# A change to a kernel

A Trainium2 kernel in raw Bass for eight cores. Each change is traced through the code before it is run; then its result is given, and at the end why.

## The inputs

From the reference program:

~~~python
kernel_name = 'mk_seq_postln_d2_jaxref_1024_09e852'
~~~

The reference program's inputs, by name, type and shape, before any split over the cores:

~~~text
L0_attn_x: float32 [8, 2048, 1024]
L0_attn_wq: float32 [1024, 256]
L0_attn_bq: float32 [256]
L0_attn_wqc: float32 [256, 896]
L0_attn_bqc: float32 [896]
L0_attn_wqr: float32 [1024, 128]
L0_attn_bqr: float32 [128]
L0_attn_wkv: float32 [1024, 256]
L0_attn_bkv: float32 [256]
L0_attn_wkr: float32 [1024, 128]
L0_attn_bkr: float32 [128]
L0_attn_wkc: float32 [256, 896]
L0_attn_bkc: float32 [896]
L0_attn_wv: float32 [256, 1024]
L0_attn_bv: float32 [1024]
L0_attn_wo: float32 [1024, 1024]
L0_attn_bo: float32 [1024]
L0_ffn_Wg: float32 [1024, 32]
L0_ffn_W1: float32 [32, 1024, 512]
L0_ffn_W2: float32 [32, 512, 1024]
L0_ffn_W3: float32 [32, 1024, 512]
L0_ffn_Ws1: float32 [1024, 1024]
L0_ffn_Ws2: float32 [1024, 1024]
L0_ffn_Ws3: float32 [1024, 1024]
L1_attn_wq: float32 [64, 1024]
L1_attn_wk: float32 [64, 1024]
L1_attn_wv: float32 [64, 1024]
L1_attn_wo: float32 [1024, 64]
L1_ffn_w_gate: int32 [3072, 1024]
L1_ffn_w_up: int32 [3072, 1024]
L1_ffn_w_down: int32 [1024, 3072]
~~~

## The kernel

This version passes the check below. Parts that the changes do not touch are left out, as marked.

~~~python
import math
import numpy as np
import ml_dtypes
import concourse.bass as bass
import concourse.mybir as mybir
from concourse.bass import IndirectOffsetOnAxis
from concourse.bass_utils import run_bass_kernel_spmd
F32 = mybir.dt.float32
BF16 = mybir.dt.bfloat16
I32 = mybir.dt.int32
U32 = mybir.dt.uint32
U8 = mybir.dt.uint8
AF = mybir.ActivationFunctionType
ALU = mybir.AluOpType
AX = mybir.AxisListType
# ... lines 16 to 26 left out
FIRST = [0]
for _c, _dd in UNITS:
    FIRST.append(FIRST[-1] + 4 * (_c + 1))
NSTEP = FIRST[-1]
STEP = []
for _u, (_c, _dd) in enumerate(UNITS):
    for _kb in range(4 * (_c + 1)):
        STEP.append((_u, _c, _dd, _kb))
MASKED = [0]
for _u, _c, _dd, _kb in STEP:
    MASKED.append(MASKED[-1] + (_kb >= 4 * _c))
NE = 5
PAIR_LAST = {FIRST[8 * _c + 8] // 2 - 1: _c for _c in range(NCH)}
SUMMED = [0]
for _p in range(NSTEP // 2):
    SUMMED.append(SUMMED[-1] + (_p not in PAIR_LAST))
SH0, SH1, FF0, NPASS = 0, 33, 34, 40
# ... lines 44 to 49 left out
SWI = [(SH0, c) for c in range(NCH)] + [(1 + e, None) for e in range(EXP)] \
# ... lines 51 to 55 left out
def source(p):
    if p in (SH0, SH1):
# ... lines 58 to 61 left out
def loads(p):
    if source(p)[0] in ("sh", "direct"):
        return [("wd", p, i) for i in range(6)]
    return [("wl", p)]
# ... lines 66 to 73 left out
def outproj_items(tt):
    out = []
    for hf in range(2):
        out += [([("op", tt, hf, i)], i == 3) for i in range(4)]
        out[-1][0].append(("oe", tt, hf))
    return out
def router_items(tt):
    return [([("tp", tt, 0, 0)], False), ([("tp", tt, 0, 1), ("te", tt, 0)], True),
            ([("tp", tt, 1, 0)], False), ([("tp", tt, 1, 1), ("te", tt, 1)], True),
            ([("rt", tt, 0), ("xt", tt)], False), ([("rt", tt, 1), ("rl", tt)], True),
            ([("rm", tt), ("re", tt)], True)]
def norm_one(c):
    ta, tb, tc, td = [4 * c + i for i in range(4)]
    op = {tt: outproj_items(tt) for tt in (ta, tb, tc, td)}
    rt = {tt: router_items(tt) for tt in (ta, tb, tc, td)}
    for i in range(3):
        op[tc][i][0].append(("L1", ta, i))
        rt[ta][2 * i][0].append(("L1", tc, i))
    op[tc][5][0].append(("L2", ta))
    op[tc][6][0].append(("L3", ta))
    op[td][2][0].append(("L2", tb))
    op[td][4][0].append(("L3", tb))
# ... lines 96 to 108 stand in the diff
    def put(g, *items):
        fixed.setdefault(g, []).extend(items)
    put(12, *[("N", 3, 0, h) for h in range(2)], ("NQ", 3))
    put(14, *[("N", 3, 1, h) for h in range(2)])
    put(15, ("NM", 3))
    put(3, ("B", 2))
    put(18, ("lwo",))
# ... lines 116 to 126 stand in the diff
    for c in range(NCH):
        e = FIRST[8 * c + 8]
        put(e + 2, ("SE", c), ("EV", 8 * c + 7))
        if c < 3:
            for i in range(4):
                put(e + 3 + i, ("RQ", c, i))
            put(e + 7, ("HL", c))
    queue, held, spread, credit = [], False, [], 0.0
    for g in range(NSTEP + 3):
        if g < NSTEP:
            seq.append(("S", g))
        if g >= 3:
            seq.append(("X", g - 3))
            if g % 2 == 0:
# ... lines 141 to 147 stand in the diff
            it = spread.pop(0)
            seq += [it, ("NO",) + it[1:]]
            if not spread:
                queue += norm_one(it[1])
        elif queue and (credit >= 1.0 or spread):
            items, closed = queue.pop(0)
            credit -= 1.0
            seq += items
            held = not closed
    for items, closed in queue:
        seq += items
def tail_steps(seq):
    def flat(slots):
        return [it for items, closed in slots for it in items]
    def gu(c, m):
        return [("gu", SH0, c, m)]
    def up(c, m):
        return [("up", SH0, c, m)]
    def dn(c, m):
        return [("dn", SH0, c, 2 * m), ("dn", SH0, c, 2 * m + 1)]
    def rows(tt):
        return [("tp", tt, 0, 0), ("tp", tt, 0, 1), ("te", tt, 0), ("tp", tt, 1, 0), ("tp", tt, 1, 1), ("te", tt, 1),
                ("xt", tt)]
    def logits(tt):
        return [("rt", tt, 0), ("rt", tt, 1), ("rl", tt)]
    def fold(tt):
        return [("rm", tt), ("re", tt)]
# ... lines 175 to 202 stand in the diff
def expert_steps(seq):
    late = loads(AFTER[0])
    for e in range(EXP):
        for m in range(4):
            seq.append(("eg", e, m))
            if e and m < 3:
                seq += [("ed", e - 1, 2 * m), ("ed", e - 1, 2 * m + 1), ("sc", 3 * (e - 1) + m)]
            if e + 1 < EXP and m < 3:
                b = 3 * (e + 1) + m
                seq.append(("tr", b))
                if b + NXG < NBLK:
                    seq.append(("gt", b + NXG))
            if e and m == 2:
                late += loads(AFTER[e]) if e in AFTER and AFTER[e] < FF0 else []
                if e == 27:
                    seq += [("lx2", c) for c in range(3)]
            take = 1 + m % 2
            seq += late[:take]
            late = late[take:]
    return late
def combine_steps(seq, late):
    for c in range(NCH):
        for m in range(4):
            seq.append(("gu", SH1, c, m))
# ... lines 227 to 231 left out
            else:
# ... lines 233 to 235 left out
                if (c, m) == (1, 1):
                    seq += late + loads(AFTER[31])
                if (c, m) == (2, 0):
                    seq += loads(AFTER[32])
    for tt in range(12, 16):
        combine_tile(seq, tt)
    seq += loads(AFTER[SH1])
    seq += [("Q", 0), ("M2b", 15), ("t2", 14), ("kv", 13), ("kv", 14), ("t2", 15), ("Q", 1), ("My", 15),
            ("kv", 15), ("en",), ("Q", 2), ("LM", 0), ("LM", 1), ("Q", 3)]
def combine_tile(seq, tt):
    for hf in range(2):
        seq.append(("dc", tt, hf))
        n = 2 * tt + hf + NYR
        if n < 32:
            seq.append(("yl", n))
    seq.append(("M2a", tt))
    if tt >= 1:
        seq.append(("M2b", tt - 1))
    if tt >= 2:
        seq.append(("t2", tt - 2))
    if tt >= 3:
        seq.append(("kv", tt - 3))
def last_steps(seq):
# ... lines 259 to 267 left out
    for i, (p, c) in enumerate(FFN_UNITS):
        for m in range(4):
            seq.append(("gu", p, c, m))
            tt = 4 * c + 4 + m
            if p == FF0 and c < 3:
                if m >= 2:
                    seq.append(("t3", tt - 2))
                seq += out(tt)
                if m:
                    seq.append(("N2b", tt - 1))
            if p == FF0 + 1 and c < 3:
                seq += [[("N2b", 4 * c + 7), ("t3", 4 * c + 6)], [("t3", 4 * c + 7)], [], []][m]
            if i:
                q, b = FFN_UNITS[i - 1]
                seq += [("dn", q, b, 2 * m), ("dn", q, b, 2 * m + 1)]
                if q == NPASS - 1:
                    seq.append(("Za", 4 * b + m))
                    if 4 * b + m:
                        seq.append(("Zb", 4 * b + m - 1))
                if m == 3 and b == 3 and q in AFTER:
                    seq += loads(AFTER[q])
    for t in range(4):
        seq += [("dn", NPASS - 1, 3, 2 * t), ("dn", NPASS - 1, 3, 2 * t + 1), ("Za", 12 + t), ("Zb", 11 + t)]
    seq.append(("Zb", 15))
def build_sequence():
    seq = []
    for c in range(NCH):
        seq += [("A", c, m) for m in (4, 5)] + [("RP", c, nm) for nm in "qk"] \
            + [("A", c, m) for m in range(4)] + [("G7", c)] + ([("B", c - 2)] if c >= 2 else [])
        if c + 2 < NCH:
            seq.append(("lx", c + 2))
        if c == 1:
            seq += [("cast", 0), ("cast", 1)]
        for j in range(8):
            seq.append(("V", c, j))
            if c and j % 2:
                seq.append(("N", c - 1, j // 4, j // 2 % 2))
        if c:
            seq += [("NQ", c - 1), ("NM", c - 1)]
        for i in range(14):
            seq.append(("C", c, i))
# ... lines 309 to 316 left out
class SelfSem:
# ... lines 318 to 321 left out
    def mark(self, instr):
        self.n += 1
        return instr.then_inc(self.handle, 1)
    def wait(self):
        self.eng.wait_ge(self.handle, self.n)
class Kern:
    def __init__(self):
# ... lines 329 to 351 left out
        din("diagsel", [128, 8]); din("ones", [128, 128])
# ... lines 353 to 374 left out
        self.diagsel = sb("diagsel_s", [128, 8], F32)
# ... lines 376 to 380 left out
        self.nr = sb("nr", [128, 8], F32)
        self.diag = sb("diag", [128, 8], F32)
        self.mhalf = sb("mhalf", [128, 1], F32)
# ... lines 384 to 402 left out
    def memory(self):
# ... lines 404 to 426 left out
        self.hot = [f(190464 + 1024 * i, 256).rearrange("p (s n) -> p s n", s=2) for i in range(2)]
# ... lines 428 to 467 left out
    def bank(self, slot, n=1):
        b = BANK[slot]
        return self.psum[:, b * 512:(b + n) * 512]
# ... lines 471 to 475 left out
    def use(self, key):
        slot, n = self.filled[key]
        return self["full_" + slot], n, self["free_" + slot], slot
    def stats(self, tt):
        return self.st[:, (tt % 4) * 24:(tt % 4) * 24 + 24]
def pass_end(p):
    if SH0 < p < SH1:
        return ("ed", p - 1, 5)
    return ("dc", 15, 1) if p == SH1 else ("dn", p, 3, 7)
# ... lines 485 to 490 left out
def wait_pass(K, eng, p):
    if BEFORE[p] is not None:
        full, n, free, slot = K.use(pass_end(BEFORE[p]))
# ... lines 494 to 498 left out
        full, n, free, slot = K.use(("op", 15, 1))
        eng.wait_ge(full, n)
    elif p == 3:
        eng.wait_ge(K["score"], NSTEP)
        full, n, free, slot = K.use(("gu", SH0, 2, 3))
# ... lines 504 to 509 left out
    slot = "b%d" % ((28 * c + order) % 6)
    n, free, full = K.take(slot, ("A", c, m))
# ... lines 512 to 523 left out
        full, n, evacuated, slot = K.use(("A", c, 1))
        t.wait_ge(evacuated, n)
    slot = "b%d" % ((28 * c + 6 + j) % 6)
    n, free, full = K.take(slot, ("V", c, j))
# ... lines 528 to 540 left out
        full, n, evacuated, slot = K.use(("A", c, 3))
        t.wait_ge(evacuated, n)
    slot = "b%d" % ((28 * c + 14 + i) % 6)
    n, free, full = K.take(slot, ("C", c, i))
# ... lines 545 to 551 left out
def pe_norms(K, t, c, w, h):
    slot = "f7" if c == 3 else fslot(w)
    if h == 0:
        n, free, full = K.take(slot, ("N", c, w))
# ... lines 556 to 565 left out
def pe_bound(K, t, c):
    n, free, full = K.take("f7", ("B", c))
    t.wait_ge(free, n)
    t.wait_ge(K["diag"], c + 1)
    t.matmul(K.bank("f7")[:, 0:8], K.ones, K.diag, start=True, stop=True).then_inc(full, 1)
def pe_score(K, t, g):
    u, c, dd, kb = STEP[g]
# ... lines 573 to 587 left out
    u, c, dd, kb = STEP[g]
# ... lines 589 to 602 left out
    u, c, dd, kb = STEP[2 * pair]
    if dd == 0 and kb == 0:
        n, free, full = K.take("f6", ("SM", c))
# ... lines 606 to 615 left out
def pe_broadcast(K, t, c, dd):
    slot = "f7" if c < 3 else fslot(dd)
    n, free, full = K.take(slot, ("BC", c, dd))
# ... lines 619 to 625 left out
def pe_outproj(K, t, tt, hf, i):
# ... lines 627 to 629 left out
    if r == 0 and hf == 0 and i == 0:
        for dd in (6, 7):
            full, n, normed, slot = K.use(("BC", c, dd))
            t.wait_ge(normed, n)
    slot = filler(tt, hf)
    if i == 0:
        n, free, full = K.take(slot, ("op", tt, hf))
# ... lines 637 to 646 left out
    slot = filler(tt, hf)
    if i == 0:
        n, free, full = K.take(slot, ("tp", tt, hf))
# ... lines 650 to 659 left out
    slot = filler(tt, tt)
    if i == 0:
        n, free, full = K.take(slot, ("rt", tt))
# ... lines 663 to 672 left out
def pe_table(K, t, j):
    c, i = j // 8, j % 8
    slot = filler(4 * c, 1)
    if i == 0:
        n, free, full = K.take(slot, ("tb", c))
        t.wait_ge(free, n)
    t.wait_ge(K["hot"], j + 1)
    for q in range(2):
        mm = t.matmul(K.bank(slot)[:, 0:192], K.hot[j % 2][:, q, :], K.val[j % 2][:, q, :, :],
# ... lines 682 to 684 left out
    slot = filler(tt, tt + 1)
    n, free, full = K.take(slot, ("rm", tt))
# ... lines 687 to 690 left out
def pe_prefix(K, t, c):
    slot = filler(4 * c, 0)
    n, free, full = K.take(slot, ("pf", c))
# ... lines 694 to 704 left out
    full, n, free, slot = K.use(("A", c, m))
# ... lines 706 to 712 left out
    full, n, free, slot = K.use(("C", c, i))
# ... lines 714 to 716 left out
    a.activation(dst, K.bank(slot), AF.Gelu, bias=b[:, m:m + 1]).then_inc(free, 1)
# ... lines 718 to 721 left out
def act_exp(K, a, g):
    u, c, dd, kb = STEP[g]
    a.wait_ge(K["score"], g + 1)
    if dd == 0 and kb == 0:
        full, n, copied, slot = K.use(("B", c))
# ... lines 727 to 736 left out
    a.activation(K.E[g % NE][:, :, 128 * j:512], ps[:, :, 128 * j:512], AF.Exp,
                 bias=K.negmb[:, c * 8 + dd:c * 8 + dd + 1], scale=0.125).then_inc(K["exp"], 1)
def act_route(K, a, c):
    a.wait_ge(K["rsub"], c + 1)
    a.activation(K.sub, K.sub, AF.Exp)
    a.activation(K.t4, K.t4, AF.Exp).then_inc(K["rexp"], 1)
def rsqrt_guess(K, v, own, x, half, r):
    bits = r.bitcast(I32)
    v.tensor_scalar(half, x, -0.5, None, ALU.mult)
    own.mark(v.tensor_scalar(bits, x.bitcast(I32), 1, None, ALU.arith_shift_right))
    own.wait()
    own.mark(v.tensor_scalar(bits, bits, -1.0, RSQRT_MAGIC, ALU.mult, ALU.add))
def rsqrt_steps(K, v, own, n, half, r, a):
    own.wait()
    for _ in range(n):
        own.mark(v.tensor_tensor(a, r, r, ALU.mult))
        own.wait()
        own.mark(v.tensor_tensor(a, a, half, ALU.mult))
# ... lines 755 to 763 stand in the diff
    if c == 0 and nm == "q":
        v.wait_ge(K["bias"], 16 * 4)
    if nm == "q":
        v.wait_ge(K["cs%d" % (c % 2)], 32 * (c // 2 + 1))
    v.wait_ge(full, n)
    if c:
        v.wait_ge(K["g7"], 2 * c)
    ps, sin, r, x = K.bank(slot), K.sin[c % 2], K.rot[nm], K.rope[nm]
    v.scalar_tensor_tensor(r[0:64, :], ps[64:128, :], K.bA[64:128, m:m + 1], sin[64:128, :], ALU.add, ALU.mult)
    v.scalar_tensor_tensor(r[64:128, :], ps[0:64, :], K.bA[0:64, m:m + 1], sin[0:64, :], ALU.add, ALU.mult)
    v.scalar_tensor_tensor(x, ps, K.bA[:, m:m + 1], K.cos[c % 2], ALU.add, ALU.mult).then_inc(free, 1)
    v.wait_ge(free, n)
    v.tensor_tensor(x, x, r, ALU.add).then_inc(K["roped"], 1)
def dve_value(K, v, c, j):
    tt, hf = 4 * c + j // 2, j % 2
    full, n, free, slot = K.use(("V", c, j))
    v.wait_ge(full, n)
    v.tensor_tensor(K.v[:, tt, 4 * hf:4 * hf + 4, :], K.bank(slot).rearrange("p (d n) -> p d n", d=4),
                    K.bv_b[:, hf * 512:(hf + 1) * 512].rearrange("p (d n) -> p d n", d=4),
                    ALU.add).then_inc(free, 1)
def dve_square(K, v, c, dd):
    if dd < 7:
        full, n, free, slot = K.use(("C", c, dd))
        v.wait_ge(free, n)
    else:
        v.wait_ge(K["g7"], 2 * c + 2)
    if c and dd == 0:
        full, n, free, slot = K.use(("N", c - 1, 1))
# ... lines 792 to 824 stand in the diff
    v.tensor_copy(K.negmb[:, c * 8:(c + 1) * 8], K.bank(slot)[:, 0:8]).then_inc(free, 1)
def dve_mask(K, v, g):
    u, c, dd, kb = STEP[g]
    j = kb - 4 * c
    e = K.E[g % NE][:, :, 128 * j:128 * j + 128]
    v.wait_ge(K["exp"], g + 1)
    v.tensor_tensor(e, e, K.tri.rearrange("p (i n) -> p i n", i=1).broadcast_to([128, 2, 128]),
                    ALU.mult).then_inc(K["msk"], 1)
def dve_evac(K, v, u):
    c, dd = UNITS[u]
    v.wait_ge(K["ctx"], FIRST[u + 1])
    if u >= 8:
        full, n, normed, slot = K.use(("BC", c - 1, dd))
        v.wait_ge(normed, n)
    v.tensor_copy(K.cx[:, dd, :], K.bank("d%d" % (4 + u % 2))).then_inc(K["cxe"], 1)
def dve_sums(K, v, c):
    full, n, free, slot = K.use(("SM", c))
    v.wait_ge(full, n)
# ... lines 843 to 850 left out
    v.tensor_tensor(rec[:, a:512], ps[0:64, a:512], rec[:, a:512], ALU.add).then_inc(free, 1)
def dve_recip(K, v, c, i):
    full, n, free, slot = K.use(("SM", c))
# ... lines 854 to 856 left out
def dve_split(K, v, own, c):
    v.wait_ge(K["rcp"], 4 * c + 4)
    if c:
        full, n, free, slot = K.use(("BC", c - 1, 7))
        v.wait_ge(full, n)
    own.mark(v.tensor_copy(K.hl[0:64, :], K.rec[:, :]))
    own.wait()
    v.tensor_tensor(K.hl[64:128, :], K.rec[:, :], K.hl[0:64, :], ALU.subtract).then_inc(K["hl"], 1)
def dve_norm(K, v, c, dd):
    full, n, free, slot = K.use(("BC", c, dd))
    v.wait_ge(full, n)
    v.wait_ge(K["cxe"], 8 * c + dd + 1)
    v.tensor_tensor(K.q[:, c, dd, :], K.cx[:, dd, :], K.bank(slot), ALU.mult).then_inc(free, 1)
def dve_bias(K, v, own):
    own.mark(v.memset(K.bo2, 0.0))
    own.wait()
    v.wait_ge(K["bo"], 16)
    own.mark(v.tensor_copy(K.bo2[0:1, :], K.bo_f))
    own.wait()
    v.tensor_tensor(K.bo2[32:33, :], K.bo_f, K.bo2[0:1, :], ALU.subtract).then_inc(K["bo2"], 1)
def dve_outproj(K, v, tt, hf):
    full, n, free, slot = K.use(("op", tt, hf))
# ... lines 879 to 882 left out
    v.tensor_tensor(y, y, K.bank(slot), ALU.add).then_inc(free, 1)
    v.wait_ge(free, n)
    v.bn_stats(K.stats(tt)[:, 6 * hf:6 * hf + 6], y).then_inc(K["st"], 1)
def dve_norm1_stats(K, v, own, tt, part):
    s = K.st[:, (tt % 4) * 24:(tt % 4) * 24 + 48].rearrange("p (t w) -> p t w", t=2)
    x, half, a, r = (s[:, :, i:i + 1] for i in (14, 15, 16, 17))
    own.wait()
    if part == 0:
# ... lines 891 to 893 left out
        own.mark(op)
        own.wait()
        own.mark(v.tensor_scalar(x, s[:, :, 13:14], LNEPS, None, ALU.add))
        own.wait()
        rsqrt_guess(K, v, own, x, half, r)
    if part == 1:
        rsqrt_steps(K, v, own, 2, half, r, a)
    if part == 2:
        rsqrt_steps(K, v, own, 1, half, r, a)
        own.mark(v.scalar_tensor_tensor(s[:, :, 18:19], s[:, :, 12:13], -1.0, r, ALU.mult, ALU.mult))
def dve_norm1_row(K, v, own, tt):
    s = K.stats(tt)
    own.wait()
    if tt >= 2:
        v.wait_ge(K["xn%d" % (tt % 2)], 16 * (tt // 2))
    v.tensor_scalar(K.xb[tt % 2], K.y[:, tt, :], s[:, 17:18], s[:, 18:19], ALU.mult, ALU.add).then_inc(K["xb1"], 1)
def dve_norm1_y(K, v, own, tt):
# ... lines 911 to 913 left out
    else:
        own.wait()
    y = K.y[:, tt, :]
    v.tensor_scalar(y, y, s[:, 17:18], s[:, 18:19], ALU.mult, ALU.add).then_inc(K["yn1"], 1)
def dve_transpose32(K, v, tt, hf):
    full, n, free, slot = K.use(("tp", tt, hf))
# ... lines 920 to 931 left out
        full, n, free, slot = K.use(("tp", tt, hf))
# ... lines 933 to 936 left out
def act_norm1_row(K, a, tt):
    if tt == 12:
        full, n, copied, slot = K.use(("tb", 2))
# ... lines 940 to 944 left out
    full, n, free, slot = K.use(("tp", tt, 1))
# ... lines 946 to 952 left out
        full, n, free, slot = K.use(("tp", tt, hf))
# ... lines 954 to 956 left out
    full, n, free, slot = K.use(("rt", tt))
# ... lines 958 to 962 left out
def dve_slots(K, v, own, c):
    full, n, free, slot = K.use(("pf", c))
    v.wait_ge(full, n)
    pr = K.bank(slot)[:, 0:128].rearrange("p (t o e) -> p t o e", t=4, o=1)
    v.tensor_tensor(K.tmp.rearrange("p (t r e) -> p t r e", t=4, r=4),
                    K.oh.rearrange("p (t r e) -> p t r e", t=4, r=4),
                    pr.broadcast_to([128, 4, 4, 32]), ALU.mult).then_inc(free, 1)
    v.wait_ge(free, n)
    own.mark(v.reduce_sum(K.pos.rearrange("p (s o) -> p s o", o=1),
                          K.tmp.rearrange("p (s e) -> p s e", s=16), axis=AX.X))
    if c < 3:
        own.mark(v.reduce_sum(K.mtot.rearrange("p (e o) -> p e o", o=1),
                              K.M.rearrange("p (t e) -> p e t", t=4), axis=AX.X))
    v.wait_ge(K["rexp"], c + 1)
    own.mark(v.reduce_sum(K.se.rearrange("p (t o) -> p t o", o=1),
                          K.sub.rearrange("p (t e) -> p t e", t=4), axis=AX.X))
    own.wait()
    if c < 3:
        own.mark(v.tensor_tensor(K.mrun, K.mrun, K.mtot, ALU.add))
    own.mark(v.tensor_scalar(K.jj, K.pos, 128.0, None, ALU.is_ge))
    own.mark(v.reciprocal(K.se, K.se))
    own.wait()
    own.mark(v.scalar_tensor_tensor(K.jj, K.pos, 256.0, K.jj, ALU.is_ge, ALU.add))
    v.tensor_tensor(K.wt.rearrange("p (t r) -> p t r", t=4), K.t4.rearrange("p (t r) -> p t r", t=4),
                    K.se.rearrange("p (t o) -> p t o", o=1).broadcast_to([128, 4, 4]), ALU.mult)
    own.wait()
    v.scalar_tensor_tensor(K.blk, K.ixf, 3.0, K.jj, ALU.mult, ALU.add)
    v.scalar_tensor_tensor(K.lane, K.jj, -128.0, K.pos, ALU.mult, ALU.add).then_inc(K["slot"], 1)
def dve_place(K, v, j):
# ... lines 992 to 999 left out
    v.tensor_tensor(K.hot[j % 2], lane.broadcast_to([128, 2, 128]), one.broadcast_to([128, 2, 128]),
                    ALU.is_equal)
    for q in range(2):
        s = 2 * i + q
        v.tensor_scalar(K.val[j % 2][:, q, 0, :], K.iota[:, 0:NBLK], K.blk[:, s:s + 1],
                        K.number[:, 16 * c + s:16 * c + s + 1], ALU.is_equal, ALU.mult)
        op = v.tensor_scalar(K.val[j % 2][:, q, 1, :], K.iota[:, 0:NBLK], K.blk[:, s:s + 1],
                             K.wt[:, s:s + 1], ALU.is_equal, ALU.mult)
    op.then_inc(K["hot"], 1)
def dve_table(K, v, own, c):
    full, n, free, slot = K.use(("tb", c))
# ... lines 1011 to 1015 left out
    prior, m, added, s = K.use(("tb", c - 1))
    v.wait_ge(added, m)
    v.tensor_tensor(K.tab, K.tab, new, ALU.add).then_inc(free, 1)
# ... lines 1019 to 1022 left out
    own.mark(v.tensor_scalar(empty, K.tab[:, 0, :], 0.0, float(BIG), ALU.is_equal, ALU.mult))
    own.wait()
    own.mark(v.scalar_tensor_tensor(empty, K.tab[:, 0, :], -1.0, empty, ALU.add, ALU.add))
    own.wait()
    own.mark(v.tensor_copy(K.pair, empty))
    own.wait()
    v.tensor_scalar(K.token, K.pair, 2, None, ALU.arith_shift_right).then_inc(K["tabs"], 1)
def dve_logits(K, v, tt):
    full, n, free, slot = K.use(("rm", tt))
    v.wait_ge(full, n)
    v.tensor_copy(K.lgc[:, (tt % 4) * 32:(tt % 4) * 32 + 32], K.bank(slot)[:, 0:32]).then_inc(free, 1)
def dve_choose(K, v, own, c):
    for r in range(4):
        full, n, free, slot = K.use(("rm", 4 * c + r))
# ... lines 1037 to 1039 left out
    own.mark(op)
    own.wait()
# ... lines 1042 to 1046 left out
    own.mark(op)
# ... lines 1048 to 1052 left out
    own.wait()
    own.mark(v.tensor_copy(K.ixf.rearrange("p (t r) -> p t r", t=4),
                           K.ix8.rearrange("p (t e) -> p t e", t=4)[:, :, 0:4]))
    own.wait()
    own.mark(v.tensor_tensor(K.oh.rearrange("p (s e) -> p s e", s=16),
# ... lines 1058 to 1060 left out
    own.wait()
    own.mark(v.reduce_sum(K.tmp[:, 0:128].rearrange("p (t e) -> p t e", t=4),
                          K.oh.rearrange("p (t r e) -> p t e r", t=4, r=4), axis=AX.X))
    own.wait()
    v.tensor_copy(K.M, K.tmp[:, 0:128]).then_inc(K["M"], 1)
def pe_gate_up(K, t, p, c, m):
    s = SET[p]
    if m == 0:
        t.wait_ge(K[LOADED[p][0]], LOADED[p][1])
        if p == SH0:
# ... lines 1071 to 1080 left out
    slot = "p%d" % (m % 2)
    n, free, full = K.take(slot, ("gu", p, c, m))
# ... lines 1083 to 1092 left out
def pe_down(K, t, p, c, j):
    s, hb = SET[p], K.h[HSLOT[p, c]]
    r, hf = j // 2, j % 2
    if j == 0:
        t.wait_ge(K[LOADED[p][3]], LOADED[p][2])
        for m in (2, 3):
            full, n, multiplied, slot = K.use(("gu", p, c, m))
            t.wait_ge(multiplied, n)
    slot = "d%d" % (4 + hf)
    n, free, full = K.take(slot, ("dn", p, c, j))
# ... lines 1103 to 1110 left out
def pe_down_combine(K, t, tt, hf):
    c, r, i = tt // 4, tt % 4, 2 * tt + hf
    s, hb = SET[SH1], K.h[HSLOT[SH1, c]]
    if r == 0 and hf == 0:
        t.wait_ge(K[LOADED[SH1][3]], LOADED[SH1][2])
        for m in (2, 3):
            full, n, multiplied, slot = K.use(("gu", SH1, c, m))
            t.wait_ge(multiplied, n)
    slot = "d%d" % (4 + hf)
    n, free, full = K.take(slot, ("dc", tt, hf))
# ... lines 1121 to 1136 left out
    slot = "p%d" % (m % 2)
    n, free, full = K.take(slot, ("eg", e, m))
# ... lines 1139 to 1154 left out
    slot = "d%d" % (4 + hf)
    n, free, full = K.take(slot, ("ed", e, j))
# ... lines 1157 to 1162 left out
    slot = fslot(b)
    n, free, full = K.take(slot, ("tr", b))
# ... lines 1165 to 1171 left out
    slot = "d%d" % (4 + tt % 2) if norm == 3 and tt < 4 else fslot(tt)
    n, free, full = K.take(slot, ("t%d" % norm, tt))
# ... lines 1174 to 1180 left out
    slot = fslot(tt)
    n, free, full = K.take(slot, ("kv", tt))
# ... lines 1183 to 1192 left out
    slot = "d%d" % (4 + c % 2)
    n, free, full = K.take(slot, ("Q", c))
# ... lines 1195 to 1203 left out
    n, free, full = K.take("p0", ("en",))
# ... lines 1205 to 1213 left out
    slot = fslot(hf)
    n, free, full = K.take(slot, ("LM", hf))
# ... lines 1216 to 1221 left out
    slot = lslot(tt, hf)
    n, free, full = K.take(slot, ("ou", tt, hf))
# ... lines 1224 to 1230 left out
def act_gate(K, a, p, c, m):
    full, n, free, slot = K.use(("gu", p, c, m))
    a.wait_ge(full, n)
    if p == SH0 and c < 2 and m == 0:
# ... lines 1235 to 1239 left out
    full, n, free, slot = K.use(("eg", e, m))
# ... lines 1241 to 1244 left out
    full, n, free, slot = K.use(("tr", b))
# ... lines 1246 to 1252 left out
    full, n, free, slot = K.use(("ed", e, j))
# ... lines 1254 to 1267 left out
    full, n, free, slot = K.use(("t3", tt - 2) if tt >= 2 else ("t2", tt + 14))
# ... lines 1269 to 1277 left out
    full, n, free, slot = K.use(("t%d" % norm, tt))
# ... lines 1279 to 1282 left out
    full, n, free, slot = K.use(("Q", c))
# ... lines 1284 to 1287 left out
    full, n, free, slot = K.use(("LM", 1))
# ... lines 1289 to 1297 left out
def dve_up(K, v, p, c, m):
    full, n, free, slot = K.use(("gu", p, c, m))
    v.wait_ge(K["silu"], silu_count((p, c), m))
    hb = K.h[HSLOT[p, c]][:, m, :]
    v.tensor_tensor(hb, hb, K.bank(slot, 2)[:, 512:1024], ALU.mult).then_inc(free, 1)
def dve_down(K, v, p, c, j):
    full, n, free, slot = K.use(("dn", p, c, j))
    tt, hf = 4 * c + j // 2, j % 2
    y = K.y[:, tt, hf * 512:(hf + 1) * 512]
    if p == SH0:
# ... lines 1308 to 1312 left out
    else:
        f, m, added, s = K.use(("dn", p - 1, c, j))
        v.wait_ge(added, m)
    v.wait_ge(full, n)
    if p >= FF0:
        v.scalar_tensor_tensor(y, K.bank(slot), INVQ * INVQ, y, ALU.mult, ALU.add).then_inc(free, 1)
    else:
        v.tensor_tensor(y, y, K.bank(slot), ALU.add).then_inc(free, 1)
# ... lines 1321 to 1323 left out
def dve_expert_up(K, v, e, m):
    full, n, free, slot = K.use(("eg", e, m))
    v.wait_ge(K["silu"], silu_count((e + 1, None), m))
    hb = K.h[HSLOT[e + 1, None]][:, m, 0:CAP]
    v.tensor_tensor(hb, hb, K.bank(slot, 2)[:, 512:512 + CAP], ALU.mult).then_inc(free, 1)
def dve_expert_down(K, v, e, j):
# ... lines 1330 to 1332 left out
    full, n, free, slot = K.use(("ed", e, j))
# ... lines 1334 to 1340 left out
    v.tensor_scalar(K.og[b % NOG][:, 0:512], K.bank(slot), K.tab[:, 1, b:b + 1], None,
                    ALU.mult).then_inc(free, 1)
def dve_combine(K, v, tt, hf):
    full, n, free, slot = K.use(("dc", tt, hf))
    f, m, added, s = K.use(("dn", SH0, tt // 4, 2 * (tt % 4) + hf))
# ... lines 1346 to 1348 left out
    v.tensor_tensor(y, y, K.bank(slot), ALU.add).then_inc(free, 1)
    v.wait_ge(free, n)
    v.bn_stats(K.stats(tt)[:, 6 * hf:6 * hf + 6], y).then_inc(K["st"], 1)
def dve_linear_out(K, v, tt, hf):
    full, n, free, slot = K.use(("ou", tt, hf))
# ... lines 1354 to 1356 left out
    v.tensor_tensor(y, y, K.bank(slot), ALU.add).then_inc(free, 1)
# ... lines 1358 to 1368 left out
def dve_norm_row(K, v, tt, norm):
# ... lines 1370 to 1373 left out
        full, n, free, slot = K.use(prior)
        v.wait_ge(full, n)
    v.tensor_scalar(K.xb2[tt % 2], K.y[:, tt, :], s[:, 17:18], s[:, 18:19], ALU.mult,
                    ALU.add).then_inc(K["row%d" % norm], 1)
def dve_keyval(K, v, tt):
    full, n, free, slot = K.use(("kv", tt))
# ... lines 1380 to 1382 left out
    full, n, free, slot = K.use(("en",))
# ... lines 1384 to 1386 left out
    full, n, free, slot = K.use(("LM", 0))
    v.wait_ge(full, n)
    v.tensor_copy(K.l1m[:, 0:512], K.bank(slot)[0:64, :]).then_inc(free, 1)
def dve_final(K, v, tt):
# ... lines 1391 to 1393 left out
    v.tensor_scalar(y, y, s[:, 17:18], s[:, 18:19], ALU.mult, ALU.add).then_inc(K["outv"], 1)
def pool_rstd(K, g, own, tt, norm):
# ... lines 1396 to 1409 left out
    own.mark(g.tensor_scalar(s[:, 14:15], s[:, 13:14], LNEPS, None, ALU.add))
    own.wait()
    own.mark(g.tensor_tensor(s[:, 17:18], s[:, 14:15], K.mhalf, ALU.pow))
    own.wait()
    g.tensor_scalar(s[:, 18:19], s[:, 12:13], s[:, 17:18], -1.0, ALU.mult, ALU.mult).then_inc(K["rs"], 1)
def tensor_program(K, t):
    for it in SEQ:
        kind, at = it[0], it[1:]
# ... lines 1418 to 1423 left out
        elif kind == "N":
            pe_norms(K, t, *at)
        elif kind == "B":
# ... lines 1427 to 1429 left out
        elif kind == "X":
# ... lines 1431 to 1433 left out
        elif kind == "BC":
# ... lines 1435 to 1443 left out
        elif kind == "pf":
            pe_prefix(K, t, *at)
        elif kind == "hot":
            pe_table(K, t, *at)
        elif kind == "gu":
            pe_gate_up(K, t, *at)
        elif kind == "dn":
# ... lines 1451 to 1459 left out
        elif kind in ("t2", "t3"):
# ... lines 1461 to 1471 left out
def scalar_program(K, a):
    for it in SEQ:
        kind, at = it[0], it[1:]
# ... lines 1475 to 1482 left out
        elif kind == "RX":
            act_route(K, a, *at)
        elif kind == "L2" and at[0] >= 12:
# ... lines 1486 to 1490 left out
        elif kind == "gu":
# ... lines 1492 to 1502 left out
        elif kind in ("N2b", "Ny"):
            act_norm_y(K, a, at[0], 3)
        elif kind in ("t2", "t3"):
            act_rows_back(K, a, at[0], int(kind[1]))
        elif kind == "Q":
            act_query(K, a, *at)
        elif kind == "LM" and at[0] == 1:
            act_linear_map(K, a)
        elif kind == "Zb":
            act_final(K, a, *at)
def vector_program(K, v):
    own = SelfSem(v, K["dve"])
    v.memset(K.mrun, 0.0)
    for it in SEQ:
        kind, at = it[0], it[1:]
        if kind == "RP":
            dve_rope(K, v, *at)
            if at == (2, "k"):
                dve_bias(K, v, own)
        elif kind == "V":
            dve_value(K, v, *at)
        elif kind == "C" and at[1] < 7:
            dve_square(K, v, *at)
# ... lines 1526 to 1534 stand in the diff
            if STEP[at[0]][3] >= 4 * STEP[at[0]][1]:
                dve_mask(K, v, *at)
        elif kind == "EV":
            dve_evac(K, v, *at)
        elif kind == "SE":
            dve_sums(K, v, *at)
        elif kind == "RQ":
            dve_recip(K, v, *at)
        elif kind == "HL":
            dve_split(K, v, own, *at)
        elif kind == "NO":
            dve_norm(K, v, *at)
        elif kind == "oe":
            dve_outproj(K, v, *at)
        elif kind == "L1":
            dve_norm1_stats(K, v, own, *at)
        elif kind == "L2" and at[0] < 12:
            dve_norm1_row(K, v, own, *at)
        elif kind == "L3":
# ... lines 1554 to 1562 left out
        elif kind == "R2":
            dve_choose(K, v, own, *at)
        elif kind == "R3":
            dve_slots(K, v, own, *at)
        elif kind == "pl":
            dve_place(K, v, *at)
        elif kind == "tb":
            dve_table(K, v, own, *at)
        elif kind == "up" or (kind == "gu" and at[0] != SH0):
            dve_up(K, v, *at)
        elif kind == "dn":
# ... lines 1574 to 1580 left out
        elif kind in ("M2a", "N2a", "Za"):
            dve_aggregate(K, v, at[0], {"M": 2, "N": 3, "Z": 4}[kind[0]])
# ... lines 1583 to 1588 left out
        elif kind == "LM" and at[0] == 0:
            dve_linear_map(K, v)
        elif kind == "ou":
            dve_linear_out(K, v, *at)
        elif kind == "Zb":
            dve_final(K, v, *at)
def pool_input(K, g, c):
    x = K.d["xt"][c].rearrange("p (k n) -> p k n", k=8)
    for i in range(2):
        g.dma_start(K.xt[c % 2][:, 4 * i:4 * i + 4, :],
                    x[:, 4 * i:4 * i + 4, :]).then_inc(K["xt%d_%d" % (c % 2, i)], 16)
def pool_square(K, g, c, dd):
    if dd < 7:
        full, n, free, slot = K.use(("C", c, 7 + dd))
        g.wait_ge(free, n)
    else:
        g.wait_ge(K["g7"], 2 * c + 1)
    if c and dd == 0:
        full, n, free, slot = K.use(("N", c - 1, 0))
# ... lines 1608 to 1616 stand in the diff
    if i == 0:
        g.wait_ge(K["slot"], 4)
        for j in range(2):
            g.wait_ge(K["xn%d" % j], 128)
            g.wait_ge(K["x1s%d" % j], 128)
    if i == 3:
        g.wait_ge(K["tabs"], 1)
    if i == 4:
        full, n, free, slot = K.use(("gu", SH0, 3, 3))
        g.wait_ge(full, n)
    g.memset(K.xg[i], 0.0).then_inc(K["xgz"], 1)
def pool_gather(K, g, b):
    if b == 0:
        for i in range(3):
            pool_clear(K, g, i)
        g.wait_ge(K["tabs"], 1)
    if b in (3, 4, 5):
        pool_clear(K, g, b)
# ... lines 1635 to 1637 left out
        full, n, free, slot = K.use(("tr", b - NXG))
        g.wait_ge(full, n)
    g.indirect_dma_start(K.xg[b % NXG], None, K.xn1, IndirectOffsetOnAxis(K.token[:, b:b + 1], 0),
                         bounds_check=K.edge["rows"], oob_is_err=False).then_inc(K["xg%d" % (b % NXG)], 16)
def pool_scatter(K, g, b):
    for hf in range(2):
        full, n, evacuated, slot = K.use(("ed", b // 3, 2 * (b % 3) + hf))
# ... lines 1645 to 1648 left out
def pool_weights(K, g, p, i):
    s, (kind, w) = SET[p], source(p)
    if p == SH0 and i in (0, 4):
        full, n, free, slot = K.use(("op", 7 if i == 0 else 11, 1))
# ... lines 1653 to 1661 left out
    s, (kind, w) = SET[p], source(p)
# ... lines 1663 to 1672 left out
def gpsimd_program(K, g):
    own = SelfSem(g, K["pool"])
    K.edge = {"rows": g.to_reg(S - 1), "pairs": g.to_reg(4 * S - 1)}
    wA = K.d["wA"]
    for m in (4, 5, 0, 1, 2, 3):
        g.dma_start(K.wA[:, m], wA[m].rearrange("p (k n) -> p k n", k=8)).then_inc(K["wA%d" % m], 16)
        if m == 4:
            pool_input(K, g, 0)
    g.dma_start(K.wv, K.d["wv"].rearrange("p (k n) -> p k n", k=2)).then_inc(K["wv"], 16)
    g.dma_start(K.wc["k"], K.d["wkc"].rearrange("p (k n) -> p k n", k=2)).then_inc(K["wkc"], 16)
    g.dma_start(K.wc["q"], K.d["wqc"].rearrange("p (k n) -> p k n", k=2)).then_inc(K["wqc"], 16)
    pool_input(K, g, 1)
    own.mark(g.memset(K.mhalf, -0.5))
    for it in SEQ:
        kind, at = it[0], it[1:]
        if kind == "lx":
            full, n, free, slot = K.use(("A", at[0] - 2, 3))
            g.wait_ge(full, n)
            pool_input(K, g, at[0])
        elif kind == "C" and at[1] >= 7:
# ... lines 1693 to 1698 stand in the diff
                g.wait_ge(full, n)
            g.dma_start(K.wo, K.d["wo"].rearrange("p (k n) -> p k n", k=8)).then_inc(K["wo"], 16)
        elif kind == "cast":
            pool_cast(K, g, *at)
        elif kind == "gt":
            pool_gather(K, g, *at)
        elif kind == "sc":
            pool_scatter(K, g, *at)
        elif kind == "wd":
            pool_weights(K, g, *at)
        elif kind == "wl" and source(at[0])[0] == "ffn":
            pool_ffn_weights(K, g, *at)
        elif kind == "wl1":
            pool_linear_weights(K, g)
        elif kind in ("M2a", "N2a", "Za"):
            pool_rstd(K, g, own, at[0], {"M": 2, "N": 3, "Z": 4}[kind[0]])
def sync_rope_tables(K, s, c):
    s.dma_start(K.cos[c % 2], K.d["ropecos"][:, c * 512:(c + 1) * 512]).then_inc(K["cs%d" % (c % 2)], 16)
    s.dma_start(K.sin[c % 2], K.d["ropesin"][:, c * 512:(c + 1) * 512]).then_inc(K["cs%d" % (c % 2)], 16)
def sync_constants(K, s):
# ... lines 1719 to 1723 left out
    s.dma_start(K.diagsel, d["diagsel"]).then_inc(K["const"], 16)
# ... lines 1725 to 1739 left out
        full, n, free, slot = K.use(("C", 3, 13))
# ... lines 1741 to 1747 left out
def sync_last_rows_in(K, s, tt):
    full, n, normed, slot = K.use(("BC", 3, 2 * (tt - 12) + 1))
    s.wait_ge(normed, n)
    full, n, normed, slot = K.use(("BC", 3, 2 * (tt - 12)))
    s.wait_ge(normed, n)
    s.dma_start(K.y[:, tt, :], K.d["xr"][tt * 128:(tt + 1) * 128, :]).then_inc(K["ly3_%d" % (tt - 12)], 16)
def sync_weights(K, s, p):
    wait_pass(K, s, p)
    k = STAGED.index(p - 1)
    s.wait_ge(K["cast%d" % (k % 2)], 16 * (k // 2 + 1))
    s.dma_start(K.w13f[SET[p]], K.stage[k][:, 0:8192]).then_inc(K[LOADED[p][0]], 16)
    s.dma_start(K.w2f[SET[p]], K.stage[k][:, 8192:12288]).then_inc(K[LOADED[p][3]], 16)
def sync_tokens(K, s, c, again):
    if not again:
        s.wait_ge(K["score"], FIRST[31] + 4 * (c + 1))
# ... lines 1763 to 1765 left out
        full, n, free, slot = K.use(("ed", 26, 5))
# ... lines 1767 to 1778 left out
        full, n, free, slot = K.use(("dc", (i - NYR) // 2, (i - NYR) % 2))
# ... lines 1780 to 1784 left out
def sync_program(K, s):
# ... lines 1786 to 1792 left out
    for it in SEQ:
        kind, at = it[0], it[1:]
# ... lines 1795 to 1801 left out
        elif kind == "L2":
# ... lines 1803 to 1826 left out
    K = Kern()
# ... lines 1828 to 1846 left out
def prep_shared(inputs):
# ... lines 1848 to 1858 left out
    out["bA"] = np.ascontiguousarray(np.stack([a["bkv"][0:128], a["bkv"][128:256], a["bq"][0:128],
                                               a["bq"][128:256], a["bqr"], a["bkr"]], axis=1))
# ... lines 1861 to 1865 left out
    emb = np.concatenate([freqs, freqs], axis=1)
# ... lines 1867 to 1875 left out
    out["normsel"] = np.concatenate([np.tile(r < 16, (128, 1)), np.tile(r >= 16, (128, 1))], axis=1).astype(bf)
# ... lines 1877 to 1880 left out
    dd = np.arange(8)[None, :]
    out["diagsel"] = (p == 32 * (dd % 4) + 16 * (dd // 4)).astype(f)
# ... lines 1883 to 1887 left out
    out["wex"] = np.stack([np.concatenate([tiles(w["W1"][e], 8), tiles(w["W3"][e], 8),
                                           tiles(w["W2"][e], 4)], axis=1) for e in range(EXP)])
    cut = [slice(512 * i, 512 * (i + 1)) for i in range(6)]
    out["wsh"] = np.stack([np.concatenate([tiles(w["Ws1"][:, c], 8), tiles(w["Ws3"][:, c], 8),
                                           tiles(w["Ws2"][c], 4)], axis=1) for c in cut[:2]])
    gate, up = (np.asarray(inputs["L1_ffn_w_" + nm]).T for nm in ("gate", "up"))
    down = np.asarray(inputs["L1_ffn_w_down"]).T
    out["wff"] = np.stack([np.concatenate([tiles(gate[:, c], 8), tiles(up[:, c], 8),
                                           tiles(down[c], 4)], axis=1) for c in cut]).astype(np.int32)
    l1 = {nm: np.asarray(inputs["L1_attn_" + nm], f).T for nm in ("wq", "wk", "wv", "wo")}
    out["l1wq"] = tiles(l1["wq"], 8)
    out["l1wkv"] = tiles(np.concatenate([l1["wk"], l1["wv"]], axis=1), 8)
    out["l1wo"] = np.ascontiguousarray(l1["wo"])
    return out
def kernel(**inputs):
    x = np.asarray(inputs["L0_attn_x"], np.float32)
    shared = prep_shared(inputs)
    K = build_program()
    in_maps = []
    for c in range(8):
# ... lines 1908 to 1911 left out
        in_maps.append(m)
    res = run_bass_kernel_spmd(K.nc, in_maps, core_ids=list(range(8)))
    return np.stack([np.asarray(r["y_out"]) for r in res.results], axis=0)
~~~

## The check

Each version is built for the chip and then run in the instruction-level simulator with its race detector on. The run must end, and the outputs must be finite and agree with the reference within bounds. A version can fail by a data race, a semaphore race, a deadlock, NaN or inf, wrong values, a read of memory that it has not written, or a refusal by the build. The simulator fills memory that was never written with NaN and refuses most reads of bytes that still belong to an earlier tile.

## Change 1, to the kernel above

~~~diff
--- before.py
+++ after.py
@@ -96,13 +96,20 @@
     for late, tt in ((tb, tc), (tc, td)):
         rt[late][4][0].append(("L2", tt))
         rt[late][5][0].append(("L3", tt))
+    if c:
+        op[tb][0][0].insert(0, ("R2", c - 1))
+        op[tb][4][0].insert(0, ("R3", c - 1))
+        op[tb][6][0].append(("pl", 8 * c - 8))
+        op[tb][7][0].append(("pl", 8 * c - 7))
+        op[tb] = op[tb][:4] + [([("RX", c - 1), ("pf", c - 1)], True)] + op[tb][4:] + slot_table(c - 1)
     out = op[ta] + op[tb] + op[tc] + op[td] + rt[ta] + rt[tb] + rt[tc] + rt[td]
-    out += [([("R2", c)], True), ([], True), ([("RX", c), ("pf", c)], True), ([], True), ([("R3", c)], True)]
-    j = 8 * c
-    out += [([("pl", j), ("pl", j + 1)], True)]
-    for i in range(0, 6, 2):
-        out += [([("hot", j + i), ("pl", j + i + 2), ("hot", j + i + 1), ("pl", j + i + 3)], False)]
-    return out + [([("hot", j + 6), ("hot", j + 7), ("tb", c)], True)]
+    if c == 2:
+        out += [([("R2", c)], True), ([], True), ([], True), ([("RX", c), ("pf", c)], True), ([], True)]
+        out += [([("R3", c)], True), ([], True), ([("pl", 8 * c), ("pl", 8 * c + 1)], True)] + slot_table(c)
+    return out
+def slot_table(c):
+    out = [([("hot", 8 * c + i)] + ([("pl", 8 * c + i + 2)] if i < 6 else []), False) for i in range(7)]
+    return out + [([("hot", 8 * c + 7), ("tb", c)], True)]
 PACE = 0.9
 def attention_steps(seq):
     fixed = {}
@@ -116,11 +123,13 @@
     put(24, ("B", 3))
     put(19, ("cast", 2))
     put(22, ("cast", 3))
-    for k in range(4, 14):
+    for k in range(4, 10):
         put(46 + 25 * (k - 4), ("cast", k))
-    put(285, *[("wd", SH0, i) for i in range(6)])
-    put(296, ("cast", 14))
-    put(320, ("cast", 15))
+    put(188, *[("wd", SH0, i) for i in range(4)])
+    for k in range(10, 13):
+        put(206 + 25 * (k - 10), ("cast", k))
+    put(270, ("wd", SH0, 4), ("wd", SH0, 5))
+    put(288, ("cast", 13))
     for u in range(31):
         if u % 8 != 7:
             put(FIRST[u + 1] + 2, ("EV", u))
@@ -141,7 +150,7 @@
                 seq.append(("SM", (g - 4) // 2))
         seq += fixed.get(g, [])
         for c in range(3):
-            if g == FIRST[8 * c + 8] + 8:
+            if g == FIRST[8 * c + 8] + (10 if c else 8):
                 spread = [("BC", c, dd) for dd in range(8)]
         credit = min(credit + PACE, 2.0)
         if spread and not held:
@@ -175,28 +184,33 @@
     seq += [("lt", c) for c in range(3)]
     seq += [("RQ", 3, i) for i in range(4)] + [("HL", 3)] + gu(0, 0) + gu(0, 1)
     for dd in range(8):
-        seq += [("BC", 3, dd), ("NO", 3, dd)] + (up(0, 0) if dd == 5 else [])
+        seq += [("BC", 3, dd), ("NO", 3, dd)]
         if dd % 2:
             seq += [("ly3", 12 + dd // 2)]
-    seq += up(0, 1) + gu(0, 2)
-    seq += flat(outproj_items(12)) + flat(outproj_items(13)) + loads(1)
-    seq += [("L1", 12, i) for i in range(3)] + up(0, 2) + gu(0, 3)
-    seq += flat(outproj_items(14)) + [("L3", 12), ("L2", 12), ("L3", 13)] + flat(outproj_items(15))
-    seq += loads(2) + rows(12) + [("L2", 13)] + rows(13) + [("L1", 14, i) for i in range(3)] + up(0, 3) + gu(1, 0)
-    seq += logits(12) + [("L3", 14), ("L2", 14)] + fold(12) + logits(13) + [("L3", 15)] + rows(14) + [("L2", 15)]
-    seq += fold(13) + up(1, 0) + gu(1, 1) + rows(15) + logits(14) + fold(14) + logits(15) + up(1, 1) + fold(15)
-    seq += [("R2", 3)] + gu(1, 2) + [("RX", 3), ("pf", 3)] + up(1, 2) + gu(1, 3) + [("R3", 3)]
-    seq += [("pl", 24), ("pl", 25)]
+        if dd == 4:
+            seq += up(0, 0)
+    seq += up(0, 1) + gu(0, 2) + [("cast", 14)] + loads(1)
+    seq += flat(outproj_items(12)) + up(0, 2) + gu(0, 3) + flat(outproj_items(13))
+    seq += [("L1", 12, i) for i in range(3)] + up(0, 3) + gu(1, 0)
+    seq += flat(outproj_items(14)) + [("L3", 12), ("L2", 12), ("L3", 13)] + dn(0, 0) + flat(outproj_items(15))
+    seq += loads(2) + rows(12) + [("L2", 13)] + dn(0, 1) + rows(13) + [("L1", 14, i) for i in range(3)]
+    seq += up(1, 0) + gu(1, 1) + logits(12) + [("L3", 14), ("L2", 14)] + dn(0, 2) + fold(12) + logits(13)
+    seq += [("L3", 15)] + up(1, 1) + dn(0, 3) + fold(13) + rows(14) + [("L2", 15)] + gu(1, 2) + rows(15)
+    seq += logits(14) + up(1, 2) + gu(1, 3) + fold(14) + logits(15) + up(1, 3) + dn(1, 0) + fold(15)
+    seq += [("R2", 3)] + gu(2, 0) + [("RX", 3), ("pf", 3)] + up(2, 0) + gu(2, 1) + [("R3", 3)]
+    seq += [("pl", 24), ("pl", 25)] + up(2, 1) + gu(2, 2)
     for j in range(24, 32):
         seq += [("hot", j)] + ([("pl", j + 2)] if j < 30 else [])
-    seq += up(1, 3) + dn(0, 0) + [("tb", 3)] + [("gt", b) for b in range(4)]
-    seq += dn(0, 1) + dn(0, 2) + dn(0, 3)
-    for c in (2, 3):
-        for m in range(4):
-            seq += gu(c, m) + up(c, m) + dn(c - 1, m)
-        if c == 2:
-            seq += loads(3)
-    seq += [("gt", 4), ("gt", 5)]
+        if j == 25:
+            seq += up(2, 2) + gu(2, 3)
+        if j == 27:
+            seq += up(2, 3) + dn(1, 1)
+        if j == 29:
+            seq += dn(1, 2) + dn(1, 3)
+    seq += [("tb", 3)] + [("gt", b) for b in range(4)] + loads(3)
+    for m in range(4):
+        seq += gu(3, m) + up(3, m) + dn(2, m)
+    seq += [("gt", 4), ("gt", 5), ("cast", 15)]
     seq += dn(3, 0) + dn(3, 1) + dn(3, 2) + dn(3, 3)
     for b in range(3):
         seq += [("tr", b), ("gt", b + NXG)]
@@ -755,9 +769,6 @@
         own.wait()
         own.mark(v.scalar_tensor_tensor(r, a, 1.5, r, ALU.add, ALU.mult))
         own.wait()
-def rsqrt(K, v, own, x, half, r, a):
-    rsqrt_guess(K, v, own, x, half, r)
-    rsqrt_steps(K, v, own, 3, half, r, a)
 def dve_rope(K, v, c, nm):
     m = 4 if nm == "q" else 5
     full, n, free, slot = K.use(("A", c, m))
@@ -792,33 +803,17 @@
         v.wait_ge(full, n)
     x = K.k[:, c, dd, :]
     v.tensor_tensor(K.sq[:, 8 + dd, :], x, x, ALU.mult).then_inc(K["sqk"], 1)
-def dve_query_norms(K, v, own, c):
-    full, n, free, slot = K.use(("N", c, 0))
+def dve_norm_max(K, v, own, c, w):
+    full, n, free, slot = K.use(("N", c, w))
     v.wait_ge(full, n)
-    own.mark(v.reduce_max(K.nr[:, 0:1], K.bank(slot), axis=AX.X))
-    own.wait()
-    v.tensor_scalar(K.nr[:, 1:2], K.nr[:, 0:1], 1.0, None, ALU.mult).then_inc(free, 1)
-def dve_bound(K, v, own, c):
-    full, n, free, slot = K.use(("N", c, 1))
-    v.wait_ge(full, n)
-    own.mark(v.reduce_max(K.nr[:, 2:3], K.bank(slot), axis=AX.X))
-    own.wait()
     if c:
+        v.wait_ge(K["diag"], c)
+    if w == 0 or c == 0:
+        v.reduce_max(K.nr[:, 3 * w:3 * w + 1], K.bank(slot), axis=AX.X).then_inc(free, 1)
+    else:
+        own.mark(v.reduce_max(K.nr[:, 2:3], K.bank(slot), axis=AX.X))
+        own.wait()
         v.tensor_tensor(K.nr[:, 3:4], K.nr[:, 3:4], K.nr[:, 2:3], ALU.max).then_inc(free, 1)
-    else:
-        v.tensor_copy(K.nr[:, 3:4], K.nr[:, 2:3]).then_inc(free, 1)
-    v.wait_ge(free, n)
-    own.mark(v.tensor_tensor(K.nr[:, 4:5], K.nr[:, 1:2], K.nr[:, 3:4], ALU.mult))
-    own.wait()
-    own.mark(v.tensor_scalar(K.nr[:, 4:5], K.nr[:, 4:5], 1e-20, None, ALU.max))
-    own.wait()
-    rsqrt(K, v, own, K.nr[:, 4:5], K.nr[:, 5:6], K.nr[:, 6:7], K.nr[:, 7:8])
-    own.mark(v.tensor_scalar(K.nr[:, 6:7], K.nr[:, 6:7], K.nr[:, 4:5], -0.125, ALU.mult, ALU.mult))
-    own.wait()
-    if c:
-        full, n, free, slot = K.use(("B", c - 1))
-        v.wait_ge(full, n)
-    v.tensor_scalar(K.diag, K.diagsel, K.nr[:, 6:7], None, ALU.mult).then_inc(K["diag"], 1)
 def dve_negmb(K, v, c):
     full, n, free, slot = K.use(("B", c))
     v.wait_ge(full, n)
@@ -1526,9 +1521,9 @@
             if at[1] == 6:
                 dve_square(K, v, at[0], 7)
         elif kind == "NQ":
-            dve_query_norms(K, v, own, *at)
+            dve_norm_max(K, v, own, at[0], 0)
         elif kind == "NM":
-            dve_bound(K, v, own, *at)
+            dve_norm_max(K, v, own, at[0], 1)
         elif kind == "B":
             dve_negmb(K, v, *at)
         elif kind == "S":
@@ -1608,9 +1603,26 @@
         g.wait_ge(full, n)
     x = K.q[:, c, dd, :]
     g.tensor_tensor(K.sq[:, dd, :], x, x, ALU.mult).then_inc(K["sqq"], 1)
+def pool_bound(K, g, own, c):
+    for w in range(2):
+        full, n, free, slot = K.use(("N", c, w))
+        g.wait_ge(free, n)
+    nr = lambda i: K.nr[:, i:i + 1]
+    own.mark(g.tensor_scalar(nr(4), nr(0), nr(3), 1e-20, ALU.mult, ALU.add))
+    own.wait()
+    own.mark(g.tensor_tensor(nr(5), nr(4), K.mhalf, ALU.pow))
+    own.wait()
+    own.mark(g.tensor_scalar(nr(6), nr(5), nr(4), -0.125, ALU.mult, ALU.mult))
+    own.wait()
+    if c:
+        full, n, free, slot = K.use(("B", c - 1))
+        g.wait_ge(full, n)
+    g.tensor_scalar(K.diag, K.diagsel, nr(6), None, ALU.mult).then_inc(K["diag"], 1)
 def pool_cast(K, g, k):
     if k >= 2:
         g.wait_ge(K["cast%d" % (k % 2)], 16 * (k // 2))
+    if k == 14:
+        g.wait_ge(K["ly3_1"], 16)
     g.dma_start(K.stage[k], K.d["wex"][STAGED[k]],
                 max_dma_last_dim=4096).then_inc(K["cast%d" % (k % 2)], 16)
 def pool_clear(K, g, i):
@@ -1693,6 +1705,8 @@
             pool_square(K, g, at[0], at[1] - 7)
             if at[1] == 13:
                 pool_square(K, g, at[0], 7)
+        elif kind == "NM":
+            pool_bound(K, g, own, *at)
         elif kind == "lwo":
             for w in range(2):
                 full, n, free, slot = K.use(("N", 3, w))
~~~

### Trace

1. Inventory of the diff, in order.
 - `norm_one`: R2/RX/pf/R3/pl/hot/tb of chunk c-1 move into `op[tb]` of chunk c; chunk 2 keeps its own at the end. New helper `slot_table`.
 - `attention_steps`: casts 4–9, then 10–12, then 13; SH0 weights 0–3 at g=188 and 4–5 at 270; BC spread for c=1,2 starts two steps later.
 - `tail_steps`: gu/up/dn of SH0 re-interleaved; cast 14, cast 15 and loads(1), (3) moved.
 - `rsqrt` wrapper removed.
 - `dve_query_norms`/`dve_bound` become `dve_norm_max` (K.nr columns 0, 2, 3, sem `free`).
 - New `pool_bound` on GpSimd (K.nr 4–6, K.diag, sem `diag`), dispatched at "NM".
 - `pool_cast`: k==14 waits `ly3_1`.

2. `norm_one` coverage. It runs only for c=0,1,2, since `spread` is set in `for c in range(3)`. c=1 emits R2(0), c=2 emits R2(1) and R2(2), and the tail emits R2(3). Each table is built once, in order 0,1,2,3, as `dve_table` needs with `K.use(("tb", c - 1))`.

3. Order inside `op[tb]` for c=1. Slots 0–3 are op(tb,0,0..3), with R2(0) first and oe at slot 3; then `[RX 0, pf 0]`; then slot 4 as R3(0), op(tb,1,0); pl 0 follows slot 6 and pl 1 slot 7; then the table. Could PE stall on a filler bank held by pf? op(tb,1) may wait for pf's `free`; R3 on DVE raises it and stands before that slot's own oe. R3 waits `rexp`, from RX on ScalarE, which waits `rsub`, from the earlier R2. No cycle.

4. Open accumulation. The table bank is open from hot 8c to 8c+7. `slot_table` flags the first seven entries False, so `held` keeps BC out; nothing else taking a filler bank stands between. pf is inserted after slot 3, whose flag is True, so op's group is already closed.

5. K.hot and K.val have two slots. The sequence is pl0, pl1, hot0, pl2, hot1, pl3, …, hot5, pl7, hot6, hot7. pl j+2 follows hot j, so any wait of `dve_place` on hot j refers to a matmul earlier in SEQ. The body of that wait is left out.

6. Chunk-shared DVE state: does new router work overwrite K.lgc before R2(c-1) reads it? Chunk c's logits are in `rt[...]`, after all of `op`, so R2(c-1) stands earlier on DVE. K.sub, K.t4 and K.wt are rewritten only by the next R2/R3, after table c-1 in every case, c=2 included.

7. BC spread timing. FIRST = 32, 96, 192, 320 at chunk ends. HL(c) is at e+7, so starts 40, 106, 202 all follow it. `dve_evac` for u=8c+8 waits the norm of BC(c,0): it sits at 42, 110, 210. Could a held group push BC past it, making DVE wait for its own later NO? norm_one(0), 60 slots from g≈47, is in router pairs at 106, delaying at most a step or two. norm_one(1), 32+9+28=69 slots, runs from about 125 to 202; its table is in the middle, so again only a router pair can be open. BC(1,0) and BC(2,0) land before 110 and 210.

8. SH0 weights. `pool_weights` waits full of op(7,1) for i=0 and op(11,1) for i=4; parts 1–3 and 5 follow on the same queue. Moving the items earlier keeps those waits. Did the casts formerly ahead of them supply ordering? They wait only on cast counters, which say nothing about PE. Pool may block until op 11, but op 11 needs nothing later from Pool.

9. Casts. Per parity the order is still ascending, and each waits `16 * (k // 2)` before issuing, so a consumer's count cannot be filled by a later cast. Cast 14 waits `ly3_1` ≥ 16: item ly3 13 is in the BC(3) loop, earlier in SEQ, and that load depends on BC norms, not on cast 14. Cast 15 follows on the same queue.

10. `dve_norm_max`, hand run. c=0: w=0 writes nr0, w=1 writes nr3, each raising `free` once, as before. c=1: DVE waits diag ≥ 1, writes nr0; then nr2, own wait, nr3=max. nr0 and nr3 were read by `pool_bound(0)`; its diag increment is on the last instruction, after own waits covering the earlier reads. The write-after-read is closed. nr3's read at c=1 after its write at c=0 is closed too: diag ≥ 1 implies Pool saw `free`.

11. `pool_bound`. Pool waits `free` for w=0 and 1, so nr0 and nr3 are complete. nr4, nr5, nr6 are separated by mark/wait. K.mhalf's memset is the first mark, covered by the first `own.wait()`. Does nr6 at c get rewritten while the diag instruction of c-1 reads it? Pool's `free` wait for chunk c implies DVE passed `wait_ge(K["diag"], c)`, hence that instruction finished. K.diag is rewritten only after B(c-1) is full, so the matmul has read it.

12. Legality and value. All operands are SBUF; the Trainium skill bars GpSimd from PSUM, and here DVE still reads the banks. The same engine already does `ALU.pow` with K.mhalf and pointer-times-immediate scalars in `pool_rstd`. x=q²k²+1e-20, x^-0.5·x·-0.125 is the former bound with a negligible offset. K.diagsel's load reaches Pool through N's chain as it reached DVE; PE's wait on it is among the left-out lines.

13. Deadlock over diag. Pool order is NM(0) in chunk 1, NM(1) in 2, NM(2) in 3, NM(3) at g=15. B(0) and B(1) are in chunks 2 and 3 ahead of NM(1) and NM(2); B(2) at g=3, B(3) at 24. DVE NQ(3) at 12 waits diag 3, from NM(2). Every wait points backward in SEQ. lwo and casts 2, 3 come after NM(3).

14. Tail, p0/p1. gu00, gu01, up00, up01, gu02, up02, gu03, up03, gu10, up10, gu11, up11, gu12, up12, gu13, up13, gu20, …: each gu(m) follows the up that frees its pair. dn(0,0) follows up03; dn(1,0) follows up13; dn(2,0) follows up23.

15. Tail, h buffers and d4/d5. dn(0,3) precedes gu(2,0) and dn(1,3) (after hot 29) precedes gu(3,0), so even two-slot reuse is safe in order. First dn on d4/d5 comes after op 12, whose waits on BC(3,6) and (3,7) norms imply the evacuations. gu(1,0) on ScalarE now precedes op 14; its c<2 wait is left out. If that wait named op 15, PE could still get there, since dn(0,0) needs only silu of (0,3), earlier.

16. Tail, the rest. loads(3) waits gu(SH0,2,3), issued after hot 25. gt 4 waits gu(3,3), issued before it. Filler banks see only pf and hots between fold 15 and tr 0. L1 12 follows both outprojs 12 and 13; L1 14 follows 15.

17. `rsqrt` had its visible caller in the removed `dve_bound`; guess and steps remain for `dve_norm1_stats`.

18. Weighing: no printed line yields a fault. The riskiest new access is Pool's read and rewrite of K.nr/K.diag across chunks, closed by `v.wait_ge(K["diag"], c)` with Pool's `free` and B(c-1) waits. Residual risk is the unseen wait of `act_gate` for gu(1,0) and of loads(1). The forecast is a pass.

Verdict before the run: it passes the check (chance of passing: 73 in 100).

### Result

The version passed the check.

## Why change 1 passed

A near version deadlocked:

~~~text
DeadlockException: Deadlock detected!
simulate(): machine quiescent with 5 timeline(s) still parked — deadlock:
  Core 0: ACT waits for PE, PE waits for ACT.
  Core 0: ACT is stuck at I-17243 (EventSemaphore, just before kernel.py:751): score (Sem134) is 44 and must be >= 45. PE I-1004 (Matmult, kernel.py:597) would add 1, but comes 6 instructions after I-998, where PE is stuck; 275 more instructions would add to it.
  Core 0: PE is stuck at I-998 (EventSemaphore, just before kernel.py:637): free_f7 (Sem129) is 9 and must be >= 10. ACT I-18099 (TensorCopy, kernel.py:945) would add 1, but comes 856 instructions after I-17243, where ACT is stuck; 203 more instructions would add to it.
[cut]
~~~

From that version to this one:

~~~diff
--- before.py
+++ after.py
@@ -151,5 +151,5 @@
         seq += fixed.get(g, [])
         for c in range(3):
-            if g == FIRST[8 * c + 8] + 10:
+            if g == FIRST[8 * c + 8] + (10 if c else 8):
                 spread = [("BC", c, dd) for dd in range(8)]
         credit = min(credit + PACE, 2.0)
~~~

The tightest place is the first broadcast of chunk 0. `dve_evac` for u=8 waits for the norm of BC(0,0), which DVE itself performs at NO(0,0). `put(FIRST[u + 1] + 2, ("EV", u))` places EV 8 at FIRST[9]+2 = 42. The line `(10 if c else 8)` starts chunk 0's spread at 32+8 = 40, so NO(0,0) precedes EV 8; HL(0), at 39, precedes both.

With a plain `+ 10` the spread starts at 42. Within one step `seq += fixed.get(g, [])` runs before the spread is popped, so EV 8 comes first. DVE then waits for its own later instruction.

The message fits. PE issues BC(0,0) at 42, then S 43, then likely BC(0,1) at 43, and lacks one `free_f7` (9 of 10). S 44 stays behind it, so score is 44 and ACT's exp for g=44 needs 45. The printed part does not name DVE; its stand at EV 8 is likely, from the code. The ACT copy named as a source of `free_f7` is a later adder, not the missing release.

For chunks 1 and 2 the starts 106 and 202 leave four and eight steps before EV 16 (110) and EV 24 (210). The deciding rule, that a wait must not precede its own engine's increment, follows from the code's in-order queues.

On a chip. No chip run of this version is shown, and a pass in the simulator leaves that open.

The trace in hindsight. The forecast was right. Step 7 decided it: it asked whether DVE could "wait for its own later NO" and set the starts 40, 106, 202 against 42, 110, 210, which recount correctly and match the near version's failure.

One slip: step 6, "rewritten only by the next R2/R3", is false for K.sub and K.t4, since `act_route` (RX) writes both in place. It does no harm, as that RX also follows table c-1.

Step 7's held-group estimate rests on approximate pacing. Steps 5, 12 and 15 met left-out lines: `dve_place`'s wait, PE's `diagsel` wait and `act_gate`'s wait. The pass settles these doubts for the simulator only.

To carry over. When broadcast start steps are shifted in a hand-built sequence, compare each start with the step of the evacuation that waits for its norm on the same engine. Count a tie by the order in which the step appends its items.
